# A change to a kernel

A Trainium2 kernel in Tile for eight cores. Each change is traced through the code before it is run; then its result is given, and at the end why.

## The inputs

From the reference program:

~~~python
kernel_name = 'mk_flamingo_gated_d1_seqx_r8_8b3bd0'
~~~

The reference program's inputs, by name, type and shape, before any split over the cores:

~~~text
x: bfloat16 [2, 256, 256]
ctx_512: bfloat16 [2, 512, 64]
g_xattn: bfloat16 [1]
g_ffn: bfloat16 [1]
L0_xattn_Wq: bfloat16 [256, 256]
L0_xattn_Wkv_expand: bfloat16 [512, 64]
L0_xattn_Wout: bfloat16 [256, 256]
L0_ffn_router_weight: bfloat16 [64, 256]
L0_ffn_gate_up_proj: bfloat16 [64, 256, 192]
L0_ffn_down_proj: bfloat16 [64, 96, 256]
~~~

## The kernel

This version passes the check below. Lines that stand in the diff are not repeated here, as marked.

~~~python
# ... lines 1 to 4 stand in the diff
import concourse.bass as bass
BF = mybir.dt.bfloat16
F32 = mybir.dt.float32
F16 = mybir.dt.float16
ACT = mybir.ActivationFunctionType
ALU = mybir.AluOpType
AX = mybir.AxisListType
GROUPS = [list(range(8))]
NEG = -1.0e30
def input_shard_spec():
    core = ("core_a", "core_b", "hbm")
    return {
        "x": ("core_a", ("core_b", "hbm"), None),
        "ctx_512": ("core_a", None, None),
        "L0_ffn_gate_up_proj": (core, None, None),
        "L0_ffn_down_proj": (core, None, None),
    }
SELM, THR, HM, T1 = 0, 256, 272, 274
SEL, ESEL, TRI, LOW, T2 = 0, 64, 192, 256, 320
def _tables():
    p = np.arange(128)
    i, c = p % 32, np.arange(128) % 64
    a = np.zeros((128, T1), ml_dtypes.bfloat16)
    for half in range(2):
        a[:, SELM + 128 * half : SELM + 128 * half + 128] = c[None, :] == (32 * half + i)[:, None]
    thr = np.zeros((128, 2, 4), np.float32)
    for half in range(2):
        for b in range(4):
            thr[:, half, b] = 64 * b + 32 * half + i
    a[:, HM:T1] = 0.25 * (((p[:, None] // 16) % 2) == np.arange(2)[None, :])
    a[:, THR:HM] = thr.reshape(128, 8).view(ml_dtypes.bfloat16)
    b = np.zeros((128, T2), ml_dtypes.bfloat16)
    b[:, SEL : SEL + 64] = (p[:, None] % 64) == np.arange(64)[None, :]
    b[:, ESEL : ESEL + 128] = p[:, None] == (p // 16)[None, :]
    q = np.arange(64)
    tok = 4 * (q % 16) + q // 16
    b[0:64, TRI : TRI + 64] = tok[:, None] <= tok[None, :]
    core = np.arange(8)
    b[:, LOW : LOW + 64] = -1.0 * (core[None, :] < core[:, None]).reshape(1, 64)
    return a, b
def kernel(tc, ins, outs):
    nc = tc.nc
    out = outs[0]
    x, ctx = ins["x"], ins["ctx_512"]
    wq, wkv, wo = ins["L0_xattn_Wq"], ins["L0_xattn_Wkv_expand"], ins["L0_xattn_Wout"]
    wr, wgu, wd = ins["L0_ffn_router_weight"], ins["L0_ffn_gate_up_proj"], ins["L0_ffn_down_proj"]
    t1, t2 = _tables()
    tab1_d = nc.inline_tensor(t1, name="tab1")
    tab2_d = nc.inline_tensor(t2, name="tab2")
    with (
# ... lines 55 to 68 stand in the diff
        x1r = S([128, 4, 32], BF, "x1r")
        yr = [S([128, 8, 32], BF, f"yr{t}") for t in range(4)]
        fin = [S([128, 8, 32], BF, f"fin{t}") for t in range(4)]
        shared = [a[:] for a in xh] + [tots[:], wv[:], x1r[:]] + [a[:] for a in yr + fin]
        with tc.collective(replica_groups=GROUPS, shared_outs=shared, sems=13) as cc:
            def send(i, dst, src, **pattern):
                inc = cc.remote_dma_broadcast_einops(dst, src, remote_sem=cc.sems[i], **pattern)
                cc.wait_inc(cc.sems[i], inc, acquire=[dst])
            wm = S([128, 512], BF, "wm")
            nc.vector.memset(wm[:], 0.0)
            def warm(dst, n=1, start=False):
                for _ in range(n):
                    nc.tensor.matmul(dst, wm[:, 0:128], wm[:, 0 : dst.shape[-1]], start=start, stop=True, skip_group_check=True)
            x_s = S([64, 256], BF, "x_s")
            nc.sync.dma_start(out=x_s[:], in_=x[0, :, :])
            tab1 = S([128, T1], BF, "tab1_s")
            nc.scalar.dma_start(out=tab1[:], in_=tab1_d[:, :])
            wkv_s = S([128, 4, 64], BF, "wkv_s")
            nc.sync.dma_start(out=wkv_s[:], in_=wkv[:, :].rearrange("(t p) i -> p t i", p=128))
            wq_s = S([128, 2, 256], BF, "wq_s")
            nc.scalar.dma_start(out=wq_s[:], in_=wq[:, :].rearrange("(t p) i -> p t i", p=128))
            ctx_s = S([128, 2, 64], BF, "ctx_s")
            nc.sync.dma_start(out=ctx_s[:], in_=ctx[0, 0:256, :].rearrange("(t p) l -> p t l", p=128))
            gx_s = S([128, 2], BF, "gx_s")
            nc.sync.dma_start(out=gx_s[:, 0:1], in_=ins["g_xattn"][:].partition_broadcast(128))
            nc.sync.dma_start(out=gx_s[:, 1:2], in_=ins["g_ffn"][:].partition_broadcast(128))
            wo_s = S([128, 2, 256], BF, "wo_s")
            nc.sync.dma_start(out=wo_s[:], in_=wo[:, :].rearrange("(t p) i -> p t i", p=128))
            tab2 = S([128, T2], BF, "tab2_s")
            nc.sync.dma_start(out=tab2[:], in_=tab2_d[:, :])
            wr_s = S([64, 256], BF, "wr_s")
            nc.sync.dma_start(out=wr_s[:], in_=wr[:, :])
            wgu_s = S([128, 2, 2, 768], BF, "wgu_s")
            for k in range(2):
                for gu in range(2):
                    nc.sync.dma_start(
                        out=wgu_s[:, k, gu].rearrange("p (e i) -> p e i", e=8),
                        in_=wgu[:, k * 128 : (k + 1) * 128, gu * 96 : gu * 96 + 96].rearrange("e p i -> p e i"),
                    )
            wd_s = S([128, 6, 256], BF, "wd_s")
            nc.sync.dma_start(out=wd_s[:], in_=wd[:, :, :].rearrange("e i h -> (e i) h").rearrange("(p t) h -> p t h", p=128))
            ident = S([128, 128], BF, "ident")
            one = S([128, 128], BF, "one")
            nc.gpsimd.memset(one[:], 1.0)
            nc.gpsimd.affine_select(
                ident[:], one[:], [[-1, 128]], ALU.is_equal, 0.0, base=0, channel_multiplier=1
            )
            ident16 = S([64, 64], F16, "ident16")
            mhalf = S([64, 1], F32, "mhalf")
            nc.gpsimd.memset(mhalf[:], -0.5)
            eps = S([64, 1], F32, "eps")
            nc.gpsimd.memset(eps[:], 1e-5)
            kio = S([128, 256], BF, "kio")
            nc.gpsimd.iota(kio[:], [[1, 256]], base=0, channel_multiplier=0, allow_small_or_imprecise_dtypes=True)
            va = S([128, 2, 8, 33], BF, "va")
            nc.gpsimd.memset(va[:, :, :, 32:33], 1.0)
            pid = nc.gpsimd.partition_id()
            thr = S([128, 2], F32, "thr")
            nc.gpsimd.tensor_copy(
                thr[:], tab1[:, THR:HM].bitcast(F32).rearrange("p (h b) -> p h b", h=2)[:, :, bass.ds(pid % 4, 1)].rearrange("p h b -> p (h b)")
            )
            st1 = S([64, 6], F32, "st1")
            nc.vector.bn_stats(st1[:], x_s[:])
            mv1 = S([64, 2], F32, "mv1")
            nc.vector.bn_aggr(mv1[:], st1[:])
            ve1 = S([64, 1], F32, "ve1")
            nc.vector.tensor_scalar(ve1[:], mv1[:, 1:2], 1e-5, None, ALU.add)
# ... lines 136 to 220 stand in the diff
                    )
# ... lines 222 to 338 stand in the diff
            mv2 = S([64, 2], F32, "mv2")
            nc.vector.bn_aggr(mv2[:], st2[:])
            sd2 = S([64, 1], F32, "sd2")
            nc.scalar.activation(sd2[:], mv2[:, 1:2], ACT.Sqrt, bias=eps[:])
            rstd2 = S([64, 1], F32, "rstd2")
            nc.vector.reciprocal(rstd2[:], sd2[:])
            x1b = S([64, 256], BF, "x1b")
            nc.scalar.copy(x1b[:], yx)
# ... lines 347 to 354 stand in the diff
                nc.tensor.transpose(hT_p[:, k, :], hi[:, ks], ident16[:])
            hT = S([128, 2, 2, 32], BF, "hT")
            for hf in range(2):
                nc.vector.tensor_copy(
                    hT[:, hf].rearrange("p k (t j) -> p k t j", t=2),
                    hT_p[:].rearrange("p k (j t) -> p k t j", t=4)[:, :, 2 * hf : 2 * hf + 2, :],
                )
                send(hf, xh[hf][:].rearrange("p r k c -> p r (k c)"), hT[:, hf].rearrange("p k c -> p (k c)"), repeat="R p f -> S p R f")
# ... lines 363 to 383 stand in the diff
            wrc = S([64, 1], F32, "wrc")
# ... lines 385 to 489 stand in the diff
~~~

## The check

Each version is built for the chip and then run in the instruction-level simulator with its race detector on. The run must end, and the outputs must be finite and agree with the reference within bounds. A version can fail by a data race, a semaphore race, a deadlock, NaN or inf, wrong values, a read of memory that it has not written, or a refusal by the build. The simulator fills memory that was never written with NaN and refuses most reads of bytes that still belong to an earlier tile. Tile gives a tile its slot at its first write; tiles of one tag take their slots in the order in which the code first writes them, while other ready work may be reordered; a deadlock over slots is found when the kernel is built.

## Change 1, to the kernel above

~~~diff
--- before.py
+++ after.py
@@ -1,4 +1,3 @@
-from contextlib import ExitStack
 import numpy as np
 import ml_dtypes
 from concourse import mybir
@@ -55,14 +54,11 @@
         tc.sbuf_pool(name="sb", bufs=1) as sb,
         tc.psum_pool(name="ps", bufs=1) as ps,
         tc.manual_schedule(),
-        ExitStack() as stack,
     ):
-        pa = stack.enter_context(tc.psum_pool(name="pa", bufs=1))
-        s_p = [pa.tile([128, 2, 2, 256], F32, name=f"s_p{n}") for n in range(2)]
         def S(shape, dt, name):
             return sb.tile(shape, dt, name=name)
-        def P(name, shape, dt, tag):
-            return ps.tile(shape, dt, name=name, tag=tag, bufs=2)
+        def P(name, shape, dt, bank):
+            return ps.tile(shape, dt, name=name, tag=f"bank{bank}", bufs=1)
         xh = [S([128, 8, 2, 32], BF, f"xh{h}") for h in range(2)]
         tots = S([64, 8, 1], F32, "tots")
         wv = S([8, 8, 64], BF, "wv")
@@ -136,85 +132,87 @@
             rstd1 = S([64, 1], F32, "rstd1")
             nc.gpsimd.tensor_tensor(rstd1[:], ve1[:], mhalf[:], ALU.pow)
             nc.gpsimd.tensor_copy(ident16[:], ident[0:64, 0:64])
-            om = S([128, 8, 2, 16], BF, "om")
-            nc.gpsimd.memset(om[:], 0.0)
+            om = [S([128, 4, 2, 16], BF, f"om{t}") for t in range(2)]
+            for t in range(2):
+                nc.gpsimd.memset(om[t][:], 0.0)
             low = S([64, 8], BF, "low")
             nc.gpsimd.tensor_copy(low[:], tab2[0:64, LOW : LOW + 64].rearrange("p (c r) -> p c r", c=8)[:, bass.ds(pid, 1), :].rearrange("p c r -> p (c r)"))
             mask = S([128, 2, 256], BF, "mask")
             for half in range(2):
                 nc.vector.tensor_scalar(mask[:, half, :], kio[:], thr[:, half : half + 1], NEG, ALU.is_gt, ALU.mult)
-            warm(s_p[1][:, 1].rearrange("p t k -> p (t k)"), 6, True)
-            wkvT_p = P("wkvT_p", [64, 512], BF, "t")
+            warm(P("wm_p", [128, 512], F32, 3)[:], 6, True)
+            wkT_p = P("wkT_p", [64, 256], BF, 6)
+            wvT_p = P("wvT_p", [64, 256], BF, 7)
             for t in range(4):
-                nc.tensor.transpose(wkvT_p[:, t * 128 : (t + 1) * 128], wkv_s[:, t, :], ident[:])
-            wkvT = S([64, 512], BF, "wkvT")
+                nc.tensor.transpose((wkT_p, wvT_p)[t // 2][:, t % 2 * 128 : t % 2 * 128 + 128], wkv_s[:, t, :], ident[:])
+            wkT = S([64, 256], BF, "wkT")
+            wvT = S([64, 256], BF, "wvT")
             ctxT = S([64, 256], BF, "ctxT")
-            wqT = S([128, 2, 256], BF, "wqT")
+            wqT = [S([128, 256], BF, f"wqT{k}") for k in range(2)]
             xn = S([64, 256], BF, "xn")
             xnT = S([128, 2, 64], BF, "xnT")
-            kT = S([128, 2, 256], BF, "kT")
+            kT = [S([128, 256], BF, f"kT{t}") for t in range(2)]
             qb = S([128, 2, 2, 64], BF, "qb")
+            nc.vector.tensor_scalar(xn[:], x_s[:], mv1[:, 0:1], rstd1[:], ALU.subtract, ALU.mult)
+            nc.scalar.copy(wvT[:], wvT_p[:])
+            nc.vector.tensor_copy(wkT[:], wkT_p[:])
+            wqT_p = [P(f"wqT_p{k}", [128, 256], BF, (5, 2)[k]) for k in range(2)]
+            for k in range(2):
+                for t in range(2):
+                    nc.tensor.transpose(
+                        wqT_p[k][:, t * 128 : (t + 1) * 128], wq_s[:, t, k * 128 : (k + 1) * 128], ident[:]
+                    )
+            ctxT_p = P("ctxT_p", [64, 256], BF, 4)
+            for t in range(2):
+                nc.tensor.transpose(ctxT_p[:, t * 128 : (t + 1) * 128], ctx_s[:, t, :], ident[:])
+            xnT_p = P("xnT_p", [128, 2, 64], BF, 6)
+            for k in range(2):
+                nc.tensor.transpose(xnT_p[:, k, :], xn[:, k * 128 : (k + 1) * 128], ident[0:64, 0:64])
+            nc.vector.tensor_copy(wqT[0][:], wqT_p[0][:])
+            nc.scalar.copy(ctxT[:], ctxT_p[:])
+            nc.vector.tensor_copy(wqT[1][:], wqT_p[1][:])
+            nc.vector.tensor_copy(xnT[:], xnT_p[:])
+            s_p = [P(f"s_p{r}", [128, 2, 256], F32, r) for r in range(4)]
             def add_mask(half):
                 for r in range(4):
                     rows = slice(32 * r, 32 * r + 32)
                     nc.tensor.matmul(
-                        s_p[r // 2][:, r % 2],
+                        s_p[r][:],
                         tab1[rows, SELM + half * 128 : SELM + half * 128 + 128],
                         mask[rows, half, :].unsqueeze(1).broadcast_to([32, 2, 256]),
                         start=(half == 0),
                         stop=False,
                         skip_group_check=True,
                     )
-            nc.scalar.copy(wkvT[:, 256:512], wkvT_p[:, 256:512])
-            nc.vector.tensor_copy(wkvT[:, 0:256], wkvT_p[:, 0:256])
-            ctxT_p = P("ctxT_p", [64, 256], BF, "m")
-            for t in range(2):
-                nc.tensor.transpose(ctxT_p[:, t * 128 : (t + 1) * 128], ctx_s[:, t, :], ident[:])
-            wqT_p = P("wqT_p", [128, 2, 256], BF, "t")
-            for k in range(2):
-                for t in range(2):
-                    nc.tensor.transpose(
-                        wqT_p[:, k, t * 128 : (t + 1) * 128], wq_s[:, t, k * 128 : (k + 1) * 128], ident[:]
-                    )
-            nc.scalar.copy(ctxT[:], ctxT_p[:])
-            nc.vector.tensor_scalar(xn[:], x_s[:], mv1[:, 0:1], rstd1[:], ALU.subtract, ALU.mult)
             add_mask(0)
-            xnT_p = P("xnT_p", [128, 2, 64], BF, "m")
-            for k in range(2):
-                nc.tensor.transpose(xnT_p[:, k, :], xn[:, k * 128 : (k + 1) * 128], ident[0:64, 0:64])
-            nc.vector.tensor_copy(wqT[:, 0], wqT_p[:, 0])
-            nc.scalar.copy(wqT[:, 1], wqT_p[:, 1])
-            nc.vector.tensor_copy(xnT[:], xnT_p[:])
-            kT_p = P("kT_p", [128, 2, 256], F32, "m")
-            for t in range(2):
-                nc.tensor.matmul(kT_p[:, t, :], wkvT[:, t * 128 : (t + 1) * 128], ctxT[:], start=True, stop=True)
-            nc.scalar.copy(kT[:, 0], kT_p[:, 0])
-            qT_p = P("qT_p", [128, 2, 64], F32, "t")
+            kT_p = [P(f"kT_p{t}", [128, 256], F32, (7, 4)[t]) for t in range(2)]
+            for t in range(2):
+                nc.tensor.matmul(kT_p[t][:], wkT[:, t * 128 : (t + 1) * 128], ctxT[:], start=True, stop=True)
+            qT_p = P("qT_p", [128, 2, 64], F32, 5)
             for t in range(2):
                 for k in range(2):
                     nc.tensor.matmul(
-                        qT_p[:, t, :], wqT[:, k, t * 128 : (t + 1) * 128], xnT[:, k, :], start=(k == 0), stop=(k == 1)
-                    )
+                        qT_p[:, t, :], wqT[k][:, t * 128 : (t + 1) * 128], xnT[:, k, :], start=(k == 0), stop=(k == 1)
+                    )
+            v_p = P("v_p", [128, 2, 256], F32, 6)
+            for kt in range(2):
+                nc.tensor.matmul(v_p[:, kt, :], ctxT[:, kt * 128 : (kt + 1) * 128], wvT[:], start=True, stop=True)
             add_mask(1)
-            v_p = P("v_p", [128, 2, 256], F32, "m")
-            for kt in range(2):
-                nc.tensor.matmul(
-                    v_p[:, kt, :], ctxT[:, kt * 128 : (kt + 1) * 128], wkvT[:, 256:512], start=True, stop=True
-                )
+            nc.scalar.copy(kT[0][:], kT_p[0][:])
+            nc.scalar.copy(kT[1][:], kT_p[1][:])
             nc.vector.tensor_tensor(
                 qb[:],
                 qT_p[:].unsqueeze(2).broadcast_to([128, 2, 2, 64]),
                 tab1[:, HM : HM + 2].unsqueeze(1).unsqueeze(3).broadcast_to([128, 2, 2, 64]),
                 ALU.mult,
             )
-            nc.scalar.copy(kT[:, 1], kT_p[:, 1])
             for t in range(2):
                 for r in range(4):
                     rows = slice(32 * r, 32 * r + 32)
                     nc.tensor.matmul(
-                        s_p[r // 2][:, r % 2, t, :],
+                        s_p[r][:, t, :],
                         qb[rows, t, :, :].rearrange("p a q -> p (a q)"),
-                        kT[rows, t, :],
+                        kT[t][rows, :],
                         start=False,
                         stop=(t == 1),
                         skip_group_check=True,
@@ -222,117 +220,109 @@
             nc.scalar.copy(va[:, :, :, 0:32], v_p[:].rearrange("p t (a c) -> p t a c", a=8))
             tg = S([128, 2], F32, "tg")
             nc.scalar.activation(tg[:], gx_s[:], ACT.Tanh)
-            woT_p = P("woT_p", [128, 2, 256], BF, "t")
+            woT_p = P("woT_p", [128, 2, 256], BF, 5)
             for t in range(2):
                 for o in range(2):
                     nc.tensor.transpose(
                         woT_p[:, t, o * 128 : (o + 1) * 128], wo_s[:, o, t * 128 : (t + 1) * 128], ident[:]
                     )
-            wrT_p = P("wrT_p", [128, 2, 64], BF, "t")
+            wrT_p = P("wrT_p", [128, 2, 64], BF, 7)
             for k in range(2):
                 nc.tensor.transpose(wrT_p[:, k, :], wr_s[:, k * 128 : (k + 1) * 128], ident[0:64, 0:64])
-            nm = S([128, 2, 4], F32, "nm")
-            p_s = S([128, 2, 4, 256], BF, "p_s")
-            woT = S([128, 2, 256], BF, "woT")
-            wrT = S([128, 2, 64], F16, "wrT")
-            pT = S([128, 2, 4, 2, 128], BF, "pT")
-            rc = S([128, 8], F32, "rc")
-            omf = om[:].rearrange("p a b c -> p (a b c)")
-            oT = S([128, 2, 64], BF, "oT")
-            def neg_max(t, r, n):
-                nc.vector.tensor_reduce(
-                    nm[:, t, r : r + n], s_p[r // 2][:, r % 2 : r % 2 + n, t, :], AX.X, ALU.max, negate=True
-                )
-            def exps(t, r):
-                nc.scalar.activation(p_s[:, t, r, :], s_p[r // 2][:, r % 2, t, :], ACT.Exp, bias=nm[:, t, r : r + 1])
-            neg_max(0, 0, 1)
-            neg_max(0, 1, 1)
-            neg_max(0, 2, 2)
-            neg_max(1, 0, 2)
-            neg_max(1, 2, 2)
-            exps(0, 0)
-            exps(0, 1)
-            exps(0, 2)
-            exps(0, 3)
-            exps(1, 0)
-            exps(1, 1)
-            exps(1, 2)
-            exps(1, 3)
-            y_p = P("y_p", [128, 512], F32, "m")
+            y_p = P("y_p", [128, 512], F32, 4)
             dummy = y_p[:, 256:512]
             warm(dummy, 1, True)
             nc.tensor.matmul(y_p[0:64, 0:256], ident[0:64, 0:64], x_s[:], start=True, stop=False)
-            warm(dummy)
-            o_p = P("o_p", [128, 8, 33], F32, "m")
+            warm(dummy, 4)
+            nm = [S([128, 1], F32, f"nm{n}") for n in range(8)]
+            p_s = [S([128, 256], BF, f"p_s{n}") for n in range(8)]
+            woT = S([128, 2, 256], BF, "woT")
+            wrT = S([128, 2, 64], F16, "wrT")
+            pT = [S([128, 2, 128], BF, f"pT{n}") for n in range(8)]
+            pT2 = [S([128, 2, 2, 128], BF, f"pT2{n}") for n in range(3)]
+            rc = [S([128, 4], F32, f"rc{t}") for t in range(2)]
+            oT = [S([128, 64], BF, f"oT{t}") for t in range(2)]
+            o_p = {}
             pT_ps = {}
-            def trans(t, r):
-                if r % 2 == 0:
-                    pT_ps[t, r // 2] = P("pT_p", [128, 2, 2, 128], BF, "t")
-                pT_p = pT_ps[t, r // 2]
+            oT_ps = {}
+            def neg_max(n):
+                nc.vector.tensor_reduce(nm[n][:], s_p[n % 4][:, n // 4, :], AX.X, ALU.max, negate=True)
+            def exps(n):
+                nc.scalar.activation(p_s[n][:], s_p[n % 4][:, n // 4, :], ACT.Exp, bias=nm[n][:])
+            def trans(n, bank, last):
+                if last or n % 2 == 0:
+                    pT_ps[n] = P(f"pT_p{n}", [128, 2, 2, 128], BF, bank)
+                else:
+                    pT_ps[n] = pT_ps[n - 1]
                 for kt in range(2):
-                    nc.tensor.transpose(pT_p[:, r % 2, kt, :], p_s[:, t, r, kt * 128 : (kt + 1) * 128], ident[:])
-            def evac(t, r, n=2, eng=None):
-                (eng or nc.vector.tensor_copy)(pT[:, t, r : r + n], pT_ps[t, r // 2][:, r % 2 : r % 2 + n])
-            def values(t, r):
-                pair = 4 * t + r
+                    nc.tensor.transpose(
+                        pT_ps[n][:, 0 if last else n % 2, kt, :], p_s[n][:, kt * 128 : (kt + 1) * 128], ident[:]
+                    )
+            def probs(n, kt):
+                return pT2[n // 2][:, n % 2, kt, :] if n < 6 else pT[n][:, kt, :]
+            def values(n):
+                t, r = divmod(n, 4)
                 for kt in range(2):
-                    nc.tensor.matmul(
-                        o_p[:, pair, :], pT[:, t, r, kt, :], va[:, kt, pair, :], start=(kt == 0), stop=(kt == 1)
-                    )
+                    nc.tensor.matmul(o_p[t][:, r, :], probs(n, kt), va[:, kt, n, :], start=(kt == 0), stop=(kt == 1))
             def norm(t):
-                a = slice(4 * t, 4 * t + 4)
-                nc.vector.reciprocal(rc[:, a], o_p[:, a, 32])
+                nc.vector.reciprocal(rc[t][:], o_p[t][:, :, 32])
                 for b in range(2):
                     rows = slice(64 * b, 64 * b + 64)
                     nc.vector.tensor_tensor(
-                        om[rows, a, b, :],
-                        o_p[rows, a, 16 * b : 16 * b + 16],
-                        rc[rows, a].unsqueeze(2).broadcast_to([64, 4, 16]),
+                        om[t][rows, :, b, :],
+                        o_p[t][rows, :, 16 * b : 16 * b + 16],
+                        rc[t][rows].unsqueeze(2).broadcast_to([64, 4, 16]),
                         ALU.mult,
                     )
-            oT_ps = {}
-            def project(t):
-                oT_ps[t] = P("oT_p", [128, 64], F32, "t")
-                nc.tensor.matmul(oT_ps[t][:], omf[:, t * 128 : (t + 1) * 128], tab2[:, SEL : SEL + 64], start=True, stop=True)
+            def project(t, bank):
+                oT_ps[t] = P(f"oT_p{t}", [128, 64], F32, bank)
+                nc.tensor.matmul(
+                    oT_ps[t][:], om[t][:].rearrange("p a b c -> p (a b c)"), tab2[:, SEL : SEL + 64], start=True, stop=True
+                )
             def output(t):
-                nc.tensor.matmul(y_p[0:64, 0:256], oT[:, t, :], woT[:, t, :], start=False, stop=(t == 1))
-            nc.vector.tensor_scalar(woT[:], woT_p[:], tg[:, 0:1], None, ALU.mult)
+                nc.tensor.matmul(y_p[0:64, 0:256], oT[t][:], woT[:, t, :], start=False, stop=(t == 1))
+            for n in range(7):
+                neg_max(n)
+                exps(n)
+            trans(0, 6, False)
+            trans(1, 6, False)
             nc.vector.tensor_copy(wrT[:], wrT_p[:])
-            trans(0, 0)
-            warm(dummy)
-            trans(0, 1)
-            evac(0, 0)
+            nc.vector.tensor_copy(pT2[0][:], pT_ps[0][:])
+            neg_max(7)
+            exps(7)
+            warm(dummy, 3)
+            trans(2, 7, False)
+            trans(3, 7, False)
+            nc.vector.tensor_copy(pT2[1][:], pT_ps[2][:])
+            o_p[0] = P("o_p0", [128, 4, 33], F32, 6)
+            values(0)
+            values(1)
             warm(dummy, 2)
-            trans(0, 2)
-            warm(dummy)
-            trans(0, 3)
-            values(0, 0)
-            values(0, 1)
-            evac(0, 2)
-            warm(dummy, 2)
-            trans(1, 0)
-            trans(1, 1)
-            evac(1, 0)
-            values(0, 2)
-            values(0, 3)
+            trans(4, 0, False)
+            trans(5, 0, False)
+            nc.vector.tensor_copy(pT2[2][:], pT_ps[4][:])
+            values(2)
+            values(3)
+            trans(6, 2, True)
+            nc.vector.tensor_copy(pT[6][:], pT_ps[6][:, 0])
+            nc.scalar.activation(woT[:], woT_p[:], ACT.Copy, scale=tg[:, 0:1])
             norm(0)
-            warm(dummy)
-            trans(1, 2)
-            evac(1, 2, 1)
-            values(1, 0)
-            values(1, 1)
-            trans(1, 3)
-            evac(1, 3, 1, nc.scalar.copy)
-            values(1, 2)
-            project(0)
-            nc.vector.tensor_copy(oT[:, 0, :], oT_ps[0][:])
-            values(1, 3)
+            trans(7, 3, True)
+            nc.scalar.copy(pT[7][:], pT_ps[7][:, 0])
+            o_p[1] = P("o_p1", [128, 4, 33], F32, 1)
+            values(4)
+            values(5)
+            values(6)
+            project(0, 7)
+            nc.scalar.copy(oT[0][:], oT_ps[0][:])
+            values(7)
             norm(1)
             output(0)
-            project(1)
-            nc.vector.tensor_copy(oT[:, 1, :], oT_ps[1][:])
+            project(1, 0)
+            nc.vector.tensor_copy(oT[1][:], oT_ps[1][:])
             warm(dummy)
             output(1)
+            dummy = P("dummy", [128, 256], F32, 3)
             yx = y_p[0:64, 0:256]
             st2 = S([64, 6], F32, "st2")
             nc.vector.bn_stats(st2[:], yx)
@@ -347,8 +337,8 @@
             scrap = S([64, 1], F32, "scrap")
             nc.scalar.activation(scrap[:], eps[:], ACT.Exp)
             hi = S([64, 256], F16, "hi")
-            hT_p = P("hT_p", [128, 2, 64], F16, "t")
-            warm(dummy, 6)
+            hT_p = P("hT_p", [128, 2, 64], F16, 6)
+            warm(dummy[:], 7, True)
             for k in range(2):
                 ks = slice(k * 128, k * 128 + 128)
                 nc.vector.tensor_scalar(hi[:, ks], y_p[0:64, ks], mv2[:, 0:1], rstd2[:], ALU.subtract, ALU.mult)
@@ -363,21 +353,26 @@
             send(2, x1r[:], x1b[:], rearrange="R (j t) (S f) -> S (R j) t f", sizes={"t": 4, "f": 32})
             hTr = S([128, 2, 64], F16, "hTr")
             nc.scalar.copy(hTr[:].rearrange("p k (t j) -> p k t j", t=4), hT_p[:].rearrange("p k (j t) -> p k t j", t=4))
-            warm(dummy, 3)
-            lg_p = P("lg_p", [64, 64], F32, "t")
+            warm(dummy[:], 2, True)
+            lg_p = P("lg_p", [64, 64], F32, 7)
             for k in range(2):
                 nc.tensor.matmul(lg_p[:], hTr[:, k, :], wrT[:, k, :], start=(k == 0), stop=(k == 1))
-            warm(dummy, 6)
+            warm(dummy[:], 6, True)
             top = S([64, 8], F32, "top")
             nc.vector.max(top[:], lg_p[:])
+            lr = S([64, 64], F32, "lr")
+            nc.vector.match_replace(lr[:], top[:], lg_p[:], -3.0e38)
             ntop = S([64, 1], F32, "ntop")
             nc.vector.tensor_scalar(ntop[:], top[:, 0:1], -1.0, None, ALU.mult)
             ex = S([64, 64], F32, "ex")
             nc.scalar.activation(ex[:], lg_p[:], ACT.Exp, bias=ntop[:])
-            lr = S([64, 64], F32, "lr")
-            nc.vector.match_replace(lr[:], top[:], lg_p[:], -3.0e38)
             m01 = S([64, 64], BF, "m01")
             nc.vector.tensor_scalar(m01[:], lr[:], -1.0e38, None, ALU.is_le)
+            cT_p = P("cT_p", [64, 64], F32, 5)
+            nc.tensor.matmul(cT_p[:], m01[:], tab2[0:64, TRI : TRI + 64], start=True, stop=True)
+            tot = S([64, 1], F32, "tot")
+            nc.vector.tensor_copy(tot[:], cT_p[:, 63:64])
+            send(3, tots[:], tot[:], repeat="R p f -> S p R f")
             wun = S([64, 64], F32, "wun")
             ws = S([64, 1], F32, "ws")
             nc.vector.scalar_tensor_tensor(wun[:], ex[:], 1.0, m01[:], ALU.mult, ALU.mult, accum_out=ws[:])
@@ -385,105 +380,97 @@
             nc.vector.reciprocal(wrc[:], ws[:])
             wt = S([64, 64], BF, "wt")
             nc.vector.tensor_scalar(wt[:], wun[:], wrc[:], tg[0:64, 1:2], ALU.mult, ALU.mult)
-            tot = S([64, 1], F32, "tot")
-            stack.close()
-            with tc.psum_pool(name="pf", bufs=1, reuse_waits="tile") as pf:
-                wb = S([128, 512], BF, "wb")
-                hrs, hs = {}, {}
-                ht = sb.tile
-                def gate_up(n):
-                    hf, i = divmod(n, 6)
-                    gu_p = pf.tile([128, 2, 256], F32, name="gu_p", bufs=4)
-                    for gu in range(2):
-                        for k in range(2):
-                            nc.tensor.matmul(
-                                gu_p[:, gu, :],
-                                wgu_s[:, k, gu, i::6],
-                                xh[hf][:, :, k, :].rearrange("p r (t j) -> p t r j", t=2),
-                                start=(k == 0),
-                                stop=(k == 1),
-                            )
-                    sg = sb.tile([128, 256], BF, name="sg", bufs=4)
-                    nc.scalar.activation(sg[:], gu_p[:, 0, :], ACT.Silu)
-                    if n % 2 == 0:
-                        hrs[n // 2] = sb.tile([128, 2, 256], BF, name="hr", bufs=6)
-                    nc.vector.tensor_tensor(hrs[n // 2][:, n % 2, :], gu_p[:, 1, :], sg[:], ALU.mult)
-                def weigh(m):
-                    hf = m // 3
-                    h = sb.tile([128, 2, 256], BF, name="h", bufs=6)
-                    nc.vector.tensor_tensor(
-                        h[:], hrs[m][:], wb[:, 256 * hf : 256 * hf + 256].unsqueeze(1).broadcast_to([128, 2, 256]), ALU.mult
-                    )
-                    hs[m] = h
-                yt = [P(f"yt{hf}", [128, 2, 256], F32, "m") for hf in range(2)]
-                outv = out.rearrange("b s f -> (b s) f").rearrange("(p t) f -> t p f", t=4)
-                def down(t):
-                    hf, tt = divmod(t, 2)
-                    for i in range(6):
+            wb = S([128, 512], BF, "wb")
+            hrs, hs = {}, {}
+            def gate_up(n):
+                hf, i = divmod(n, 6)
+                gu_p = P(f"gu_p{n}", [128, 2, 256], F32, n % 4)
+                for gu in range(2):
+                    for k in range(2):
                         nc.tensor.matmul(
-                            yt[hf][:, tt, :],
-                            hs[3 * hf + i // 2][:, i % 2, tt * 128 : (tt + 1) * 128],
-                            wd_s[:, i, :],
-                            start=(i == 0),
-                            stop=(i == 5),
+                            gu_p[:, gu, :],
+                            wgu_s[:, k, gu, i::6],
+                            xh[hf][:, :, k, :].rearrange("p r (t j) -> p t r j", t=2),
+                            start=(k == 0),
+                            stop=(k == 1),
                         )
-                    ys = S([128, 256], BF, f"ys{t}")
-                    nc.scalar.copy(ys[:], yt[hf][:, tt, :])
-                    send(5 + t, yr[t][:], ys[:], rearrange="R p (S f) -> S p R f")
-                def finish(t):
-                    z = S([128, 32], F32, f"z{t}")
-                    nc.vector.tensor_reduce(z[:], yr[t][:].rearrange("p r f -> p f r"), AX.X, ALU.add)
-                    zb = S([128, 32], BF, f"zb{t}")
-                    nc.vector.tensor_tensor(zb[:], z[:], x1r[:, t, :], ALU.add)
-                    send(9 + t, fin[t][:], zb[:], repeat="R p f -> S p R f")
-                    nc.sync.dma_start(out=outv[t], in_=fin[t][:].rearrange("p r f -> p (r f)"))
-                gate_up(0)
-                cT_p = P("cT_p", [64, 64], F32, "t")
-                nc.tensor.matmul(cT_p[:], m01[:], tab2[0:64, TRI : TRI + 64], start=True, stop=True)
-                nc.vector.tensor_copy(tot[:], cT_p[:, 63:64])
-                send(3, tots[:], tot[:], repeat="R p f -> S p R f")
-                gate_up(1)
-                wT_p = P("wT_p", [64, 64], BF, "t")
-                nc.tensor.transpose(wT_p[:], wt[:], ident[0:64, 0:64])
-                wT = S([64, 64], BF, "wT")
-                nc.vector.tensor_copy(wT[:], wT_p[:])
-                gate_up(2)
-                off = S([64, 8], F32, "off")
-                noff = S([64, 1], F32, "noff")
-                nc.vector.scalar_tensor_tensor(
-                    off[:], tots[:].rearrange("p r c -> p (r c)"), 1.0, low[:], ALU.mult, ALU.mult, accum_out=noff[:]
+                sg = sb.tile([128, 256], BF, name="sg", bufs=4)
+                nc.scalar.activation(sg[:], gu_p[:, 0, :], ACT.Silu)
+                if n % 2 == 0:
+                    hrs[n // 2] = sb.tile([128, 2, 256], BF, name="hr", bufs=6)
+                nc.vector.tensor_tensor(hrs[n // 2][:, n % 2, :], gu_p[:, 1, :], sg[:], ALU.mult)
+            def weigh(m):
+                hf = m // 3
+                h = sb.tile([128, 2, 256], BF, name="h", bufs=6)
+                nc.vector.tensor_tensor(
+                    h[:], hrs[m][:], wb[:, 256 * hf : 256 * hf + 256].unsqueeze(1).broadcast_to([128, 2, 256]), ALU.mult
                 )
-                cap = S([64, 1], F32, "cap")
-                nc.vector.tensor_scalar(cap[:], noff[:], 128.5, None, ALU.add)
-                wk = S([64, 64], BF, "wk")
-                nc.vector.scalar_tensor_tensor(wk[:], cT_p[:], cap[:], wT[:], ALU.is_le, ALU.mult)
-                send(4, wv[:], wk[:], rearrange="R (S a) c -> S a R c")
-                for n in range(3, 8):
-                    gate_up(n)
-                wb_p = P("wb_p", [128, 512], F32, "t")
-                nc.tensor.matmul(
-                    wb_p[:],
-                    tab2[0:8, ESEL : ESEL + 128],
-                    wv[:].rearrange("a r (t j) -> a t r j", t=4),
-                    start=True,
-                    stop=True,
-                )
-                nc.scalar.copy(wb[:, 0:256], wb_p[:, 0:256])
-                nc.scalar.copy(wb[:, 256:512], wb_p[:, 256:512])
-                for m in range(3):
-                    weigh(m)
-                gate_up(8)
-                gate_up(9)
-                down(0)
-                weigh(3)
-                gate_up(10)
-                gate_up(11)
-                down(1)
-                weigh(4)
-                weigh(5)
-                down(2)
-                finish(0)
-                down(3)
-                finish(1)
-                finish(2)
-                finish(3)
+                hs[m] = h
+            outv = out.rearrange("b s f -> (b s) f").rearrange("(p t) f -> t p f", t=4)
+            def down(t):
+                hf, tt = divmod(t, 2)
+                yt = P(f"yt{t}", [128, 256], F32, (4, 6, 5, 7)[t])
+                for i in range(6):
+                    nc.tensor.matmul(
+                        yt[:],
+                        hs[3 * hf + i // 2][:, i % 2, tt * 128 : (tt + 1) * 128],
+                        wd_s[:, i, :],
+                        start=(i == 0),
+                        stop=(i == 5),
+                    )
+                ys = S([128, 256], BF, f"ys{t}")
+                nc.scalar.copy(ys[:], yt[:])
+                send(5 + t, yr[t][:], ys[:], rearrange="R p (S f) -> S p R f")
+            def finish(t):
+                z = S([128, 32], F32, f"z{t}")
+                nc.vector.tensor_reduce(z[:], yr[t][:].rearrange("p r f -> p f r"), AX.X, ALU.add)
+                zb = S([128, 32], BF, f"zb{t}")
+                nc.vector.tensor_tensor(zb[:], z[:], x1r[:, t, :], ALU.add)
+                send(9 + t, fin[t][:], zb[:], repeat="R p f -> S p R f")
+                nc.sync.dma_start(out=outv[t], in_=fin[t][:].rearrange("p r f -> p (r f)"))
+            gate_up(0)
+            wT_p = P("wT_p", [64, 64], BF, 6)
+            nc.tensor.transpose(wT_p[:], wt[:], ident[0:64, 0:64])
+            wT = S([64, 64], BF, "wT")
+            nc.vector.tensor_copy(wT[:], wT_p[:])
+            gate_up(1)
+            off = S([64, 8], F32, "off")
+            noff = S([64, 1], F32, "noff")
+            nc.vector.scalar_tensor_tensor(
+                off[:], tots[:].rearrange("p r c -> p (r c)"), 1.0, low[:], ALU.mult, ALU.mult, accum_out=noff[:]
+            )
+            cap = S([64, 1], F32, "cap")
+            nc.vector.tensor_scalar(cap[:], noff[:], 128.5, None, ALU.add)
+            wk = S([64, 64], BF, "wk")
+            nc.vector.scalar_tensor_tensor(wk[:], cT_p[:], cap[:], wT[:], ALU.is_le, ALU.mult)
+            send(4, wv[:], wk[:], rearrange="R (S a) c -> S a R c")
+            for n in range(2, 7):
+                gate_up(n)
+            wb_p = P("wb_p", [128, 512], F32, 7)
+            nc.tensor.matmul(
+                wb_p[:],
+                tab2[0:8, ESEL : ESEL + 128],
+                wv[:].rearrange("a r (t j) -> a t r j", t=4),
+                start=True,
+                stop=True,
+            )
+            nc.scalar.copy(wb[:, 0:256], wb_p[:, 0:256])
+            nc.scalar.copy(wb[:, 256:512], wb_p[:, 256:512])
+            gate_up(7)
+            for m in range(3):
+                weigh(m)
+            gate_up(8)
+            gate_up(9)
+            down(0)
+            weigh(3)
+            gate_up(10)
+            down(1)
+            gate_up(11)
+            weigh(4)
+            finish(0)
+            weigh(5)
+            down(2)
+            finish(1)
+            down(3)
+            finish(2)
+            finish(3)
~~~

### Trace

1. The diff in order.
 - Imports and pools: `ExitStack`, pool `pa` and its two 4 KiB `s_p` tiles go. `P` takes a bank number, tag `bank{n}`, `bufs=1`.
 - Preparation: `om`, `wkT`/`wvT`, `wqT`, `kT` are split per half. Banks 2 to 7 hold transposes, `s_p` becomes four one-bank tiles, `add_mask` moves.
 - Attention: `nm`, `p_s`, `pT`/`pT2`, `rc`, `oT`, `o_p` are split, with explicit banks. `woT` scaling moves to ScalarE.
 - Norm: `dummy` is reassigned to a bank 3 tile; `hT_p` takes bank 6.
 - Router: `lg_p` bank 7, `cT_p` bank 5. `send(3)` and `match_replace` come earlier.
 - FFN: pool `pf` goes. `gu_p` takes bank n%4, `yt` banks 4, 6, 5, 7; the `finish` calls are interleaved with `down`.

2. PSUM space. Tags bank0 to bank7 make eight slots. The largest tiles, `wm_p`, `s_p`, `gu_p`, `y_p`, `v_p`, `wb_p`, are 512 fp32 = 2048 bytes, exactly one bank; eight banks are 16 KiB. No tile exceeds a bank: `pT_p` is 2·2·128·2 = 1024 bytes. The old `pa`/`pf` pools and tags "t", "m" are gone. PSUM is exactly full and fits.

3. Can a one-slot tag deadlock, because a tile's first write comes before its predecessor's last read in the code? Banks 0 to 3 first.
 - Bank 0: `s_p0` is read by n=0 and n=4 in `for n in range(7)`; then `pT_p4`, read into `pT2[2]`; then `oT_p1`, read into `oT[1]`; then `gu_p0`, 4, 8.
 - Bank 1: `s_p1` (n=1, 5), `o_p1` (first write `values(4)`, last read `norm(1)`), `gu_p1`, 5, 9.
 - Bank 2: `wqT_p1`, copied to `wqT[1]` before `add_mask(0)`; `s_p2` (n=2, 6), `pT_p6`, `gu_p2`, 6, 10.
 - Bank 3: `wm_p`, only written; `s_p3` (n=3, 7; `exps(7)` stands before `trans(7, 3, True)`); `pT_p7`, copied by ScalarE; `dummy`; `gu_p3`, 7, 11.
 Every predecessor's last access is earlier in the code, so its release never waits on a later instruction.

4. Banks 4 to 7.
 - Bank 4: `ctxT_p`, `kT_p1` (copied before `y_p` is first written), `y_p` (last read by `hi`), `yt0`.
 - Bank 5: `wqT_p0`, `qT_p` (read by `qb`), `woT_p` (read by the activation), `cT_p` (last read by `wk`), `yt2`.
 - Bank 6: `wkT_p`, `xnT_p`, `v_p` (read by the `va` copy before `trans(0, 6, False)`), `pT_p0`, `o_p0` (last read `norm(0)`), `hT_p` (last read by `hTr`), `wT_p`, `yt1`.
 - Bank 7: `wvT_p`, `kT_p0`, `wrT_p` (the `wrT` copy precedes `trans(2, 7, False)`), `pT_p2`, `oT_p0`, `lg_p`, `wb_p`, `yt3`.
 No cycle over slots.

5. Are the written-bits right after the bank changes? The Trainium skill (PSUM page) says a matmul with `first_mm` clears bits over the bank × the quadrants it writes. `s_p[r]`: `add_mask(0)` starts all 512 columns; `add_mask(1)` and the score matmuls add. `y_p`: a warm with start over columns 256 to 511, then `ident @ x_s` with start on partitions 0 to 63 clears bits there; the four warms without start overwrite or add zeros in the dummy columns only. `output(0)` and `output(1)` find the bits of columns 0 to 255 set and add. No later start falls in bank 4 before `yt0`, since `warm(dummy[:], 7, True)` goes to bank 3. In `o_p[t]` each pair closes (kt=0 start, kt=1 add) before the next pair's start, and the data of closed pairs stays.

6. Different row tiles in one bank? The four 32-row matmuls of `add_mask` and of the scores go to `s_p[0]` to `s_p[3]`, one bank each, with row tile 32r. `kT_p[t]` and `v_p` contract 64 rows starting at 0. Each row tile keeps its own bank.

7. Attention indices by hand. n=0: `trans(0, 6, False)` makes `pT_ps[0]` and writes slot 0; n=1 aliases it and writes slot 1; `pT2[0]` copies both. `probs(1)` is `pT2[0][:, 1]`. n=4, 5: `pT_ps[4]` to `pT2[2]`; `probs(5)` is `pT2[2][:, 1]`. n=6, 7: only slot 0 is written and only `[:, 0]` is copied, into `pT[6]` and `pT[7]`. Slot 1 stays unwritten and unread. `pT[0]` to `pT[5]` are created but neither written nor read. `values(7)` gives t=1, r=3, `va[:, kt, 7]`, as pair 4t+r did. Names `pT20` to `pT22` do not clash with `pT0` to `pT7`.

8. Are reads after writes in place? `values(0)`, `values(1)` follow `pT2[0]`; `values(2)`, `values(3)` follow `pT2[1]`; `norm(0)` follows all four. `values(4)` to `values(7)` precede `norm(1)`, and `project(t, …)` follows `norm(t)`. `woT` is written before `output(0)`. `om[t]` is zeroed and its `[128, 4, 2, 16]` layout flattens to the same 128 columns that `omf` gave.

9. Is the new `activation(woT[:], woT_p[:], ACT.Copy, scale=tg[:, 0:1])` legal? The Trainium skill's ScalarE page gives `func(scale * in + bias)` with scale as an immediate or a per-partition pointer, and ScalarE may read PSUM at any dtype. `tg` is a written [128, 2] fp32 tile. The product equals the former DVE multiply. Legal on what is stated.

10. Preparation operands. t=0, 1 go to `wkT_p`, t=2, 3 to `wvT_p`, at offsets 0 and 128, matching columns 0 to 255 and 256 to 511 of the old `wkvT`. `xn` needs `rstd1` from GpSimd, written earlier. `wqT[k][:, t*128:]` matches the old `wqT[:, k, …]`.

11. Do the moved sends create a wait cycle between cores or a changed semaphore use? Indices stay 0 to 12, one use each. `send(3)` needs only `cT_p` and `m01`, so nothing remote except what preceded it. `wk` reads `tots` after every core sent it, and `wb_p` reads `wv` after `send(4)`. `finish(0)` now stands before `weigh(5)` on VectorE, and before `down(2)` in the code: it waits for `yr[0]` from all cores, whose `down(0)` is ahead of any `finish`. The order 5, 6, 9, 7, 10, 8, 11, 12 is the same on every core, and each needed send is earlier. `finish(3)` follows `down(3)`. Closed.

12. FFN tile lifetimes. `weigh(0..2)` follow `gate_up(7)` and use hr 0 to 2 (n 0 to 5). `weigh(3)` needs n 6, 7; `weigh(4)` n 8, 9; `weigh(5)` n 10, 11, all emitted. `down(2)` uses hs 3 to 5, after `weigh(5)`. `hr` and `h` have six slots for six tiles; `sg` rotates over four, each read by the following multiply. `cT_p` in bank 5 lives from the router to `wk`, with no bank 5 writer between.

13. Forecast. No deterministic fault was found. The riskiest new access is the tight one-slot reuse in bank 3: `dummy` after `pT_p7`. It is closed by `nc.scalar.copy(pT[7][:], pT_ps[7][:, 0])`, emitted well before, on whose release the tile waits. What remains is an unseen builder rule, such as one about never-written tiles. A pass is expected.

Verdict before the run: it passes the check (chance of passing: 86 in 100).

### Result

The version passed the check.

## Why change 1 passed

A near version deadlocked:

~~~text
concourse.bass_interp.DeadlockException: Deadlock detected!
Tile pT_p2_334 (needed by I-335, InstMatmult from kernel.py::258) is waiting for a slot of tag 'bank7' of pool 'ps' (bufs=1); all of that tag's slots are held by wrT_p_266.
If the tiles on a line above must be live at the same time, raise bufs= for their tag or give some of them another tag.
Core 0, ins I-336, InstMatmult from kernel.py::258 deadlocked waiting for instruction I-335, InstMatmult from kernel.py::258 to start in instruction I-336
Core 0, ins I-337, InstMatmult from kernel.py::258 deadlocked waiting for instruction I-336, InstMatmult from kernel.py::258 to start in instruction I-337
[cut]
~~~

From that version to this one:

~~~diff
--- before.py
+++ after.py
@@ -287,4 +287,5 @@
             trans(0, 6, False)
             trans(1, 6, False)
+            nc.vector.tensor_copy(wrT[:], wrT_p[:])
             nc.vector.tensor_copy(pT2[0][:], pT_ps[0][:])
             neg_max(7)
@@ -336,5 +337,4 @@
             scrap = S([64, 1], F32, "scrap")
             nc.scalar.activation(scrap[:], eps[:], ACT.Exp)
-            nc.scalar.copy(wrT[:], wrT_p[:])
             hi = S([64, 256], F16, "hi")
             hT_p = P("hT_p", [128, 2, 64], F16, 6)
~~~

The version gives each bank a one-slot tag, so a tile's first write waits until the tag's previous tile is released after its last access, read or write. The place that could break most easily is bank 7, where `wrT_p = P("wrT_p", [128, 2, 64], BF, 7)` is followed by `pT_p2`, first written by `trans(2, 7, False)`. The line that keeps it right is `nc.vector.tensor_copy(wrT[:], wrT_p[:])`, placed right after `trans(1, 6, False)` and so ahead of that write.

The near version read `wrT_p` only in `nc.scalar.copy(wrT[:], wrT_p[:])`, after the `scrap` activation. That copy stands behind the attention work that needs `pT_p2`. Its message says this: `pT_p2_334` waits for tag `bank7` (bufs=1), "all of that tag's slots are held by wrT_p_266". The rule comes from that message and from the checker's stated slot behaviour.

The other seven tags keep the same discipline: for instance `exps(7)` precedes `trans(7, 3, True)` in bank 3, `norm(0)` precedes `hT_p` in bank 6, and the read of `cT_p` in `wk` precedes `down(2)` in bank 5.

On a chip. No chip run of this version is shown, and a pass in the simulator leaves that open.

The trace in hindsight. The forecast was right. Steps 3 and 4 decided it by listing each bank's tiles in order of first write with their last reads; step 4 names the exact pair, "the `wrT` copy precedes `trans(2, 7, False)`". Step 13 ranks `dummy` after `pT_p7` in bank 3 as riskiest, while the near version shows the bank 7 pair as the tight one; that is a matter of ranking. The send order in step 11 holds: `down(0)`, `down(1)`, `finish(0)`, `down(2)`, `finish(1)`, `down(3)`, `finish(2)`, `finish(3)` give 5, 6, 9, 7, 10, 8, 11, 12. Two details are false, and neither bears on the result: step 1 says that banks 2 to 7 hold transposes in the preparation, but bank 3 holds the warm tile `wm_p` and then `s_p3` there, as step 3 lists, and no transpose; and step 11 says that `wk` reads `tots`, but the instruction that writes `off` and `noff` reads it, and `wk` gets the count through `cap`. The pass settles the builder doubt left in step 13, for the checker.

To carry over. When PSUM tiles move to hand-numbered one-slot tags under `tc.manual_schedule()`, list each tag's tiles in order of first write and check that every tile's last access, read or write, stands in the code before its successor's first write, late-used weight transposes included.
